# A change to a kernel

A Trainium2 kernel in Tile. Each change is traced through the code before it is run; then its result is given, and at the end why.

## The kernel

This version passes the check below. Parts that the changes do not touch are left out, as marked.

~~~python
from contextlib import ExitStack
import concourse.bass as bass
import concourse.tile as tile
from concourse import mybir
from concourse._compat import with_exitstack
# ... lines 6 to 11 stand in the diff
P = 128
HEADS = 16
HD = 64
EMB = 128
INNER = HEADS * HD
NC = INNER // P
DH = 341
FCH = [(0, 128), (128, 128), (256, 85)]
W = 32
NW = P // W
EPS = 1e-5
NEG = -1e30
LAG_PV = 2
LAG_T = 3
NVEC = 9
@with_exitstack
def body(ctx: ExitStack, tc: tile.TileContext, a, out: bass.AP):
    nc = tc.nc
    x = a["x"]
    B, S, _ = x.shape
    L = a["wqkv"].shape[0]
# ... lines 33 to 39 stand in the diff
    vp = stage1.enter_context(tc.tile_pool(name="vp", bufs=8))
    atp = stage1.enter_context(tc.tile_pool(name="atp", bufs=9))
    psum = stage1.enter_context(tc.tile_pool(name="psum", bufs=2, space=bass.MemoryType.PSUM))
    def pst(tag, bufs=2):
        return psum.tile([P, 512], F32, tag=tag, name=f"ps_{tag}", bufs=bufs)
    def tmpt(n=S):
        return tmp.tile([P, n], F32, tag="tmp", name="tmp_t")
    mm = nc.tensor.matmul
    ident = const.tile([P, P], F32, tag="ident", name="ident")
    make_identity(nc, ident)
    avg = const.tile([P, P], F32, tag="avg", name="avg")
    nc.vector.memset(avg, 1.0 / EMB)
    hsel = const.tile([P, 2], F32, tag="hsel", name="hsel")
    nc.vector.memset(hsel, 0.0)
    nc.vector.memset(hsel[0:HD, 0:1], 1.0)
    nc.vector.memset(hsel[HD:P, 1:2], 1.0)
    tabs = const.tile([P, NT, 4, HD], F32, tag="tabs", name="tabs")
    band = const.tile([P, 2, 2 * W], BF16, tag="band", name="band")
    ident16 = const.tile([P, P], BF16, tag="ident16", name="ident16")
# ... lines 59 to 73 stand in the diff
        xc = tmpt()
        nc.vector.tensor_tensor(xc, inT, mean[:, :S], ALU.subtract)
        sq = tmpt()
        nc.scalar.activation(sq, xc, AF.Square)
        var = pst("proj")
        for t in range(NT):
            mm(var[:, t : t + 1], lhsT=sq[:, t * P : (t + 1) * P], rhs=avg[:, 0:1], start=True, stop=True)
        rs = small.tile([P, NT], F32, tag="rs", name="rs")
        nc.vector.tensor_scalar(rs, var[:, 0:NT], EPS, None, ALU.add)
        nc.scalar.activation(rs, rs, AF.Sqrt)
        nc.vector.reciprocal(rs, rs)
        bc = pst("proj")
        for t in range(NT):
            nc.tensor.transpose(bc[:, t * P : (t + 1) * P], rs[:, t : t + 1].to_broadcast([P, P]), ident)
        nc.vector.tensor_tensor(outT, xc, bc[:, :S], ALU.mult)
        if g is not None:
            nc.vector.tensor_scalar(outT, outT, g, b, ALU.mult, ALU.add)
    def v_tile(xT_cols, wv, rows):
        vt = vp.tile([P, HEADS, HD + 1], F32, tag="v", name="v_t")
        nc.gpsimd.memset(vt[0:rows, :, HD : HD + 1], 1.0)
        for j in range(2):
            pv = pst("proj")
            mm(pv[0:rows, :], lhsT=xT_cols, rhs=wv[:, j * 512 : (j + 1) * 512], start=True, stop=True)
            dst = vt[0:rows, j * 8 : (j + 1) * 8, 0:HD]
            src = pv[0:rows, :].rearrange("p (h d) -> p h d", d=HD)
            if j == 0:
                nc.scalar.copy(dst, src)
            else:
                nc.vector.tensor_copy(dst, src)
        return vt
    def normalise(o):
        ov = o[:, 0 : 2 * (HD + 1)].rearrange("p (h d) -> p h d", d=HD + 1)
        rden = small.tile([P, 2, 1], F32, tag="rden", name="rden")
        nc.vector.reciprocal(rden, ov[:, :, HD : HD + 1])
        on = small.tile([P, 2, HD], F32, tag="on", name="on")
        nc.vector.tensor_tensor(on, ov[:, :, 0:HD], rden.to_broadcast([P, 2, HD]), ALU.mult)
        return on
    def attention(softmax, pv, side, first=()):
        items = [(c, t) for c in range(NC) for t in range(NT)]
        n = len(items)
        probs, ons, attnT = {}, {}, []
        at = None
        done = 0
        for k in range(n + LAG_T):
            if k < n:
                probs[k] = softmax(*items[k])
            if k < len(first):
                first[k]()
            while done < len(side) and done * n < (k + 1) * len(side):
                side[done]()
                done += 1
            if 0 <= k - LAG_PV < n:
                ons[k - LAG_PV] = normalise(pv(*items[k - LAG_PV], probs.pop(k - LAG_PV)))
            if k >= LAG_T:
                c, t = items[k - LAG_T]
                if t == 0:
                    at = pst("at", 1)
                nc.tensor.transpose(
                    at[:, t * P : (t + 1) * P], ons.pop(k - LAG_T).rearrange("p h d -> p (h d)"), ident
                )
                if t == NT - 1:
                    ac = atp.tile([P, S], F32, tag="attnT", name="attnT")
                    nc.vector.tensor_copy(ac, at[:, :S])
                    attnT.append(ac)
        return attnT
    def project_out(attnT, wo_):
        y = pst("proj")
        for c in range(NC):
            mm(y[:, :S], lhsT=wo_[:, c, :], rhs=attnT[c], start=(c == 0), stop=(c == NC - 1))
        return y
    with tc.tile_pool(name="s1", bufs=1) as s1, tc.tile_pool(name="s1r", bufs=3) as s1r:
        wq = s1.tile([P, INNER], F32, tag="wq", name="wq")
        wk = s1.tile([P, INNER], F32, tag="wk", name="wk")
        wv = s1.tile([P, INNER], F32, tag="wv", name="wv")
        wr = s1.tile([P, NC, EMB], F32, tag="wr", name="wr")
        emask = s1.tile([P, NT, S], F32, tag="emask", name="emask")
        xr = [s1.tile([P, NT, EMB], F32, tag=f"xr{b}", name=f"xr{b}") for b in range(B)]
        for b in range(B):
            nc.sync.dma_start(out=xr[b], in_=x[b].rearrange("(t p) e -> p t e", p=P))
        for t_, n_ in ((wv, "wv"), (wq, "wq"), (wk, "wk")):
            nc.scalar.dma_start(out=t_, in_=a[n_])
        nc.sync.dma_start(out=emask, in_=a["emask"])
        nc.sync.dma_start(out=wr, in_=a["wr"].rearrange("(c p) e -> p c e", p=P))
        nc.sync.dma_start(out=vecs, in_=a["vecs"])
        nc.sync.dma_start(out=band, in_=a["band"])
        nc.sync.dma_start(out=ident16, in_=a["ident16"])
        nc.sync.dma_start(out=tabs, in_=a["tabs"])
        x0T, xnT = [], []
        for b in range(B):
            xp = pst("pt")
            for t in range(NT):
                nc.tensor.transpose(xp[:, t * P : (t + 1) * P], xr[b][:, t, :], ident)
            xt = s1.tile([P, S], F32, tag=f"x0T{b}", name=f"x0T{b}")
            nc.scalar.copy(xt, xp[:, :S])
            x0T.append(xt)
        for b in range(B):
            xn = s1.tile([P, S], F32, tag=f"xnT{b}", name=f"xnT{b}")
            layernorm(x0T[b], xn)
            xnT.append(xn)
        def s1_v(b):
            return [v_tile(xnT[b][:, t * P : (t + 1) * P], wv, P) for t in range(NT)]
        def s1_qk(b, c):
            cols = slice(c * P, (c + 1) * P)
            qp = pst("proj")
            mm(qp[:, :S], lhsT=wq[:, cols], rhs=xnT[b], start=True, stop=True)
            qT = s1r.tile([P, S], F32, tag="qT", name="qT")
            nc.scalar.activation(qT, qp[:, :S], AF.Copy, scale=0.125)
            kp = pst("proj")
            mm(kp[:, :S], lhsT=wk[:, cols], rhs=xnT[b], start=True, stop=True)
            kT = s1r.tile([P, S], F32, tag="kT", name="kT")
            nc.scalar.copy(kT, kp[:, :S])
            return qT, kT
        ready = {0: (s1_v(0), {0: s1_qk(0, 0)})}
        for b in range(B):
            vts, qk = ready.pop(b)
            def softmax(c, t, qk=qk):
                qT, kT = qk[c]
                pr = s1r.tile([P, 2, S], F32, tag="pr", name="pr")
                nm = small.tile([P, 2], F32, tag="nm", name="nm")
                for h in range(2):
                    rows = slice(h * HD, (h + 1) * HD)
                    sc = pst("sc")
                    mm(sc[:, :S], lhsT=qT[rows, t * P : (t + 1) * P], rhs=kT[rows, :], start=True, stop=True)
                    nc.vector.tensor_reduce(nm[:, h : h + 1], sc[:, :S], AX.X, ALU.max, negate=True)
                    nc.scalar.activation(pr[:, h, :], sc[:, :S], AF.Exp, bias=nm[:, h : h + 1])
                return pr
            def pv(c, t, pr, vts=vts):
                o = pst("o", 1)
                pts = []
                for h in range(2):
                    pt = pst("pt")
                    for kt in range(NT):
                        nc.tensor.transpose(pt[:, kt * P : (kt + 1) * P], pr[:, h, kt * P : (kt + 1) * P], ident)
                    ptm = s1r.tile([P, S], F32, tag="ptm", name="ptm")
                    nc.vector.tensor_tensor(ptm, pt[:, :S], emask[:, t, :], ALU.mult)
                    pts.append(ptm)
                for h in range(2):
                    for kt in range(NT):
                        mm(
                            o[:, h * (HD + 1) : (h + 1) * (HD + 1)],
                            lhsT=pts[h][:, kt * P : (kt + 1) * P],
                            rhs=vts[kt][:, 2 * c + h, :],
                            start=(kt == 0),
                            stop=(kt == NT - 1),
                        )
                return o
            def step_qk(b_, c_, into):
                into[c_] = s1_qk(b_, c_)
            nothing = lambda: None
            side = []
            for c in range(1, NC):
                side += [lambda c=c, b=b, qk=qk: step_qk(b, c, qk)] + [nothing] * (NT - 1)
            if b + 1 < B:
                nxt = {}
                def step_next(b=b, nxt=nxt):
                    ready[b + 1] = (s1_v(b + 1), nxt)
                    step_qk(b + 1, 0, nxt)
                side += [step_next]
            side += [nothing] * (NC * NT - len(side))
            attnT = attention(softmax, pv, side)
# ... lines 234 to 287 stand in the diff
            scales.unsqueeze(1).to_broadcast([P, NT, 4 * HD]),
# ... lines 289 to 384 stand in the diff
                    )
# ... lines 386 to 461 stand in the diff
            g = tmpt()
            nc.scalar.activation(g[0:fn, :], gp[0:fn, 0, :], AF.Gelu, bias=vecs[0:fn, i, 6 + f : 7 + f])
            u = tmpt()
# ... lines 465 to 488 stand in the diff
        op = one_t()
        for t in range(NT):
            nc.tensor.transpose(op[:, t * P : (t + 1) * P], fin[:, t * P : (t + 1) * P], ident)
        ot = tmpt()
        nc.scalar.copy(ot, op[:, :S])
        nc.sync.dma_start(
            out=out[b].rearrange("(t p) e -> p t e", p=P),
            in_=ot.rearrange("p (t e) -> p t e", e=EMB),
        )
def _constants(n):
    import ml_dtypes
    import numpy as np
    f = np.float32
    half = np.arange(0, HD, 2, dtype=f)
    inv_freq = (f(1.0) / np.power(f(10000.0), half / f(HD))).astype(f)
    t = np.arange(n, dtype=f)
    freqs = (t[:, None] * inv_freq[None, :]).astype(f)
    base = ((half + f(0.4 * HD)) / f(1.4 * HD)).astype(f)
    power = (t - f(n // 2)) / f(W // 2)
    scale = np.power(base[None, :], power[:, None]).astype(f)
    cos, sin = np.cos(freqs), np.sin(freqs)
    inv = (f(1.0) / scale).astype(f)
    nt = n // P
    def by_token(lo, hi):
        return np.concatenate([lo, hi], 1).astype(f).reshape(nt, P, HD).transpose(1, 0, 2)
    tabs = np.stack(
        [
            by_token(cos * scale, cos * scale) * f(8.0),
            by_token(-sin * scale, sin * scale) * f(8.0),
            by_token(cos * inv, cos * inv),
            by_token(-sin * inv, sin * inv),
        ],
        axis=2,
    )
    q = np.arange(W)[:, None]
    k = np.arange(2 * W)[None, :] - W
    seen = (q >= k) & (q <= k + W)
    other = np.tile(np.where(seen, 0.0, NEG), (P // W, 1))
    first = other.copy()
    first[0:W] = np.where(seen & (k >= 0), 0.0, NEG)
    band = np.stack([first, other], 1).astype(ml_dtypes.bfloat16)
    key = np.arange(P)[:, None, None, None] + P * np.arange(nt)[None, None, :, None]
    qry = P * np.arange(nt)[None, :, None, None] + np.arange(P)[None, None, None, :]
    emask = np.where(key > qry, np.exp(-50.0), 1.0).astype(f).reshape(P, nt, n)
    ident16 = np.eye(P).astype(ml_dtypes.bfloat16)
    return {"tabs": tabs, "band": band, "emask": emask, "ident16": ident16}
def kernel(**inputs):
    import numpy as np
    import concourse.bacc as bacc
    from concourse.bass_utils import run_bass_kernel_spmd
    g = {k: np.asarray(v) for k, v in inputs.items()}
    x = g["L0_attn_x"]
    n_layers = g["L0_ffn_Wqkv"].shape[0]
    vecs = np.zeros((P, n_layers, NVEC), np.float32)
    for j, name in ((0, "L0_ffn_ln_g"), (1, "L0_ffn_ln_b"), (2, "L0_ffn_b2")):
        vecs[:, :, j] = g[name].T
    for half in range(2):
        for c, (f0, fn) in enumerate(FCH):
            vecs[:fn, :, 3 + 3 * half + c] = g["L0_ffn_b1"][:, half * DH + f0 : half * DH + f0 + fn].T
    qs, ks = g["L0_ffn_q_scale"], g["L0_ffn_k_scale"]
    swap = lambda s: np.roll(s, -(HD // 2), axis=1)
    scales = np.concatenate([qs, swap(qs), ks, swap(ks)], 1)
    arrays = {
        "x": x,
        "wq": g["L0_attn_Wq"],
        "wk": g["L0_attn_Wk"],
        "wv": g["L0_attn_Wv"],
        "wr": g["L0_attn_Wr"],
        "wqkv": g["L0_ffn_Wqkv"],
        "wo": g["L0_ffn_Wo"],
        "w1": g["L0_ffn_W1"],
        "w2": g["L0_ffn_W2"],
        "vecs": vecs,
        "scales": scales,
        **_constants(x.shape[1]),
    }
    arrays = {k: np.ascontiguousarray(v) for k, v in arrays.items()}
    nc = bacc.Bacc("TRN2", target_bir_lowering=False, num_devices=1)
    aps = {
        k: nc.dram_tensor(f"in_{k}_dram", v.shape, mybir.dt.from_np(v.dtype), kind="ExternalInput").ap()
# ... lines 569 to 575 left out
~~~

## The check

Each version is built for the chip and then run in the instruction-level simulator with its race detector on. The run must end, and the outputs must be finite and agree with the reference within bounds. A version can fail by a data race, a semaphore race, a deadlock, NaN or inf, wrong values, a read of memory that it has not written, or a refusal by the build. The simulator fills memory that was never written with NaN and refuses most reads of bytes that still belong to an earlier tile. Tile gives a tile its slot at its first write; tiles of one tag take their slots in the order in which the code first writes them, while other ready work may be reordered; a deadlock over slots is found when the kernel is built. The race detector takes semaphore waits and drains, with what follows from them, as order. Queue order serves between TensorE's matmuls and transposes, except in the row-tile case below; on another engine it does not order a compute instruction's write after an earlier compute instruction's read, whatever the distance. It also counts as data races, when nothing orders them, two engines on one PSUM bank and 32-partition quadrant, reads included; two matmuls from different row tiles of one tiling mode into one bank and quadrant; and two Pool instructions in which different Q7 cores both read or both write the same 16 partitions, the cores being counted from each operand's start partition. A wait on an engine's compute instruction covers its earlier compute instructions. Most reads of SBUF or PSUM bytes last written under another tensor's name are refused, padding included.

## Change 1, to the kernel above

~~~diff
--- before.py
+++ after.py
@@ -6,6 +6,7 @@
 from concourse.masks import make_identity
 F32 = mybir.dt.float32
 BF16 = mybir.dt.bfloat16
+I32 = mybir.dt.int32
 AF = mybir.ActivationFunctionType
 ALU = mybir.AluOpType
 AX = mybir.AxisListType
@@ -33,7 +34,7 @@
     NT = S // P
     const = ctx.enter_context(tc.tile_pool(name="const", bufs=1))
     res = ctx.enter_context(tc.tile_pool(name="res", bufs=1))
-    wts = ctx.enter_context(tc.tile_pool(name="wts", bufs=2))
+    wts = ctx.enter_context(tc.tile_pool(name="wts", bufs=1))
     tmp = ctx.enter_context(tc.tile_pool(name="tmp", bufs=7))
     small = ctx.enter_context(tc.tile_pool(name="small", bufs=4))
     stage1 = ExitStack()
@@ -59,15 +60,7 @@
     vecs = const.tile([P, L, NVEC], F32, tag="vecs", name="vecs")
     x1T = [res.tile([P, S], F32, tag=f"x1T{b}", name=f"x1T{b}") for b in range(B)]
     def new_xT():
-        return res.tile([P, S], F32, tag="xT", name="xT", bufs=B + 1)
-    def load_attn_weights(i):
-        w = wts.tile([P, 3 * INNER], F32, tag="wqkv", name=f"wqkv{i}")
-        for j in range(3):
-            nc.sync.dma_start(
-                out=w[:, j * INNER : (j + 1) * INNER],
-                in_=a["wqkv"][i, :, j * INNER : (j + 1) * INNER],
-            )
-        return w
+        return res.tile([P, S], F32, tag="xT", name="xT", bufs=B + 2)
     def layernorm(inT, outT, g=None, b=None):
         mean = pst("proj")
         mm(mean[:, :S], lhsT=avg, rhs=inT, start=True, stop=True)
@@ -234,54 +227,52 @@
             y = project_out(attnT, wr)
             nc.vector.tensor_tensor(x1T[b], y[:, :S], x0T[b], ALU.add)
     stage1.close()
-    s2 = ctx.enter_context(tc.tile_pool(name="s2", bufs=2))
-    wts2 = ctx.enter_context(tc.tile_pool(name="wts2", bufs=2))
+    s2 = ctx.enter_context(tc.tile_pool(name="s2", bufs=1))
     ps = ctx.enter_context(tc.tile_pool(name="ps2", bufs=1, space=bass.MemoryType.PSUM))
-    def load_other_weights(i):
-        o = wts2.tile([P, NC, EMB], F32, tag="wo", name=f"wo{i}")
+    def load_part(i, j):
+        w = wts.tile([P, INNER], F32, tag=f"wqkv{j}", name=f"wqkv{j}_{i}")
+        nc.sync.dma_start(out=w, in_=a["wqkv"][i, :, j * INNER : (j + 1) * INNER])
+        return w
+    def load_wo(i):
+        o = wts.tile([P, NC, EMB], F32, tag="wo", name=f"wo{i}")
         nc.sync.dma_start(out=o, in_=a["wo"][i].rearrange("(c p) e -> p c e", p=P))
-        w1 = wts2.tile([P, 2 * DH], F32, tag="w1", name=f"w1_{i}")
+        return o
+    def load_ffn(i):
+        w1 = wts.tile([P, 2 * DH], F32, tag="w1", name=f"w1_{i}")
         nc.sync.dma_start(out=w1, in_=a["w1"][i])
-        w2 = wts2.tile([P, len(FCH), EMB], F32, tag="w2", name=f"w2_{i}")
+        w2 = wts.tile([P, len(FCH), EMB], F32, tag="w2", name=f"w2_{i}")
         for f, (f0, fn) in enumerate(FCH):
             nc.sync.dma_start(out=w2[0:fn, f, :], in_=a["w2"][i, f0 : f0 + fn, :])
-        return o, w1, w2
-    def wide(tag, bufs):
-        return ps.tile([P, 2, 512], F32, tag=tag, name=f"ps_{tag}", bufs=bufs)
+        return w1, w2
     def proj_t():
-        return wide("proj", 2)
+        return ps.tile([P, 2, 512], F32, tag="proj", name="ps_proj", bufs=2)
     def att_t():
-        return wide("att", 1)
+        return ps.tile([P, 2, 512], F32, tag="att", name="ps_att", bufs=1)
     def one_t():
         return ps.tile([P, 512], F32, tag="one", name="ps_one", bufs=2)
-    def layernorm_2(inT, outT, g=None, b=None):
-        mean = one_t()
-        mm(mean[:, :S], lhsT=avg, rhs=inT, start=True, stop=True)
-        xc = tmpt()
-        nc.vector.tensor_tensor(xc, inT, mean[:, :S], ALU.subtract)
-        sq = tmpt()
-        nc.scalar.activation(sq, xc, AF.Square)
-        var = one_t()
-        for t in range(NT):
-            mm(var[:, t : t + 1], lhsT=sq[:, t * P : (t + 1) * P], rhs=avg[:, 0:1], start=True, stop=True)
-        rs = small.tile([P, NT], F32, tag="rs", name="rs")
-        nc.vector.tensor_scalar(rs, var[:, 0:NT], EPS, None, ALU.add)
-        nc.scalar.activation(rs, rs, AF.Sqrt)
-        nc.vector.reciprocal(rs, rs)
-        bc = one_t()
-        for t in range(NT):
-            nc.tensor.transpose(bc[:, t * P : (t + 1) * P], rs[:, t : t + 1].to_broadcast([P, P]), ident)
-        nc.vector.tensor_tensor(outT, xc, bc[:, :S], ALU.mult)
-        if g is not None:
-            nc.vector.tensor_scalar(outT, outT, g, b, ALU.mult, ALU.add)
+    def heads(ap):
+        return ap.rearrange("p (h d) -> p h d", d=HD)
+    def flat(pt):
+        return pt.rearrange("p a n -> p (a n)")
+    def rsqrt(v, n):
+        y = small.tile([P, n], F32, tag=f"y{n}", name="y")
+        t = small.tile([P, n], F32, tag=f"yt{n}", name="yt")
+        ti = t.bitcast(I32)
+        nc.vector.tensor_scalar(ti, v.bitcast(I32), 1, None, ALU.logical_shift_right)
+        nc.vector.tensor_scalar(y.bitcast(I32), ti, -1.0, 1597463007.0, ALU.mult, ALU.add)
+        for k in range(3):
+            nc.gpsimd.tensor_tensor(t, y, y, ALU.mult)
+            nc.gpsimd.tensor_tensor(t, t, v, ALU.mult)
+            nc.gpsimd.tensor_scalar(t, t, -0.5, 1.5, ALU.mult, ALU.add)
+            nc.gpsimd.tensor_tensor(y if k < 2 else v, y, t, ALU.mult)
     def shift_into(dst, src):
         nc.gpsimd.memset(dst[HD:P, 0:1], 0.0)
         nc.gpsimd.tensor_copy(dst[0:HD, :], src[0:HD, :])
         nc.gpsimd.tensor_copy(dst[HD:P, 1:S], src[HD:P, 0 : S - 1])
     def layer_tables(i):
-        scales = wts2.tile([P, 4 * HD], F32, tag="scales", name="scales")
+        scales = s2.tile([P, 4 * HD], F32, tag="scales", name="scales")
         nc.sync.dma_start(out=scales, in_=a["scales"][i : i + 1].to_broadcast([P, 4 * HD]))
-        lt = s2.tile([P, NT, 4, HD], F32, tag="lt", name="lt")
+        lt = s2.tile([P, NT, 4, HD], F32, tag="lt", name="lt", bufs=2)
         nc.gpsimd.tensor_tensor(
             lt.rearrange("p t f d -> p t (f d)"),
             tabs.rearrange("p t f d -> p t (f d)"),
@@ -289,96 +280,145 @@
             ALU.mult,
         )
         return lt
-    def heads(ap):
-        return ap.rearrange("p (h d) -> p h d", d=HD)
-    def flat(pt):
-        return pt.rearrange("p a n -> p (a n)")
-    def rotated(i, b, T, xs, w, lt, ss):
-        out = []
-        for j in range(2):
-            p = proj_t()
-            for a in range(2):
-                c0 = j * INNER + a * 512
-                mm(p[:, a, :], lhsT=xs[:, T * P : (T + 1) * P], rhs=w[:, c0 : c0 + 512], start=True, stop=True)
-            pf = flat(p)
-            sq = s2.tile([P, INNER], F32, tag="t1", name="sq", bufs=3)
-            nc.scalar.activation(sq, pf, AF.Square)
-            nc.vector.tensor_reduce(ss[:, j * HEADS : (j + 1) * HEADS], heads(sq), AX.X, ALU.add)
-            t0 = s2.tile([P, INNER], F32, tag="rot", name="rot", bufs=5)
-            nc.vector.tensor_tensor(
-                heads(t0), heads(pf), lt[:, T, 2 * j].unsqueeze(1).to_broadcast([P, HEADS, HD]), ALU.mult
+    class Unit:
+        def __init__(self, i, b, T):
+            self.i, self.b, self.T = i, b, T
+            self.r = [None, None]
+    def layernorm_steps(state, inT, g=None, b=None):
+        def mean():
+            m = one_t()
+            mm(m, lhsT=avg, rhs=inT(), start=True, stop=True)
+            xc = state["xc"] = tmpt()
+            nc.vector.tensor_tensor(xc, inT(), m, ALU.subtract)
+            sq = state["sq"] = tmpt()
+            nc.scalar.activation(sq, xc, AF.Square)
+        def var():
+            v = one_t()
+            for t in range(NT):
+                mm(v[:, t : t + 1], lhsT=state["sq"][:, t * P : (t + 1) * P], rhs=avg[:, 0:1], start=True, stop=True)
+            rs = state["rs"] = small.tile([P, NT], F32, tag="rs", name="rs")
+            nc.vector.tensor_scalar(rs, v[:, 0:NT], EPS, None, ALU.add)
+            rsqrt(rs, NT)
+        def scale():
+            bc = one_t()
+            for t in range(NT):
+                nc.tensor.transpose(
+                    bc[:, t * P : (t + 1) * P], state["rs"][:, t : t + 1].to_broadcast([P, P]), ident
+                )
+            h = state["h"] = s2.tile([P, S], F32, tag="hT", name="hT", bufs=2)
+            nc.vector.tensor_tensor(h, state["xc"], bc, ALU.mult)
+            if g is not None:
+                nc.vector.tensor_scalar(h, h, g, b, ALU.mult, ALU.add)
+        return mean, var, scale
+    def project(u, j):
+        p = proj_t()
+        for c in range(2):
+            mm(
+                p[:, c, :],
+                lhsT=u.xs[:, u.T * P : (u.T + 1) * P],
+                rhs=wpart[j][:, c * 512 : (c + 1) * 512],
+                start=True,
+                stop=True,
             )
-            t1 = s2.tile([P, INNER], F32, tag="t1", name="t1", bufs=3)
-            half = HD // 2
-            nc.vector.tensor_tensor(
-                t1.rearrange("p (h t d) -> p h t d", t=2, d=half),
-                pf.rearrange("p (h t d) -> p h t d", t=2, d=half)[:, :, ::-1, :],
-                lt[:, T, 2 * j + 1]
-                .rearrange("p (t d) -> p t d", t=2)
-                .unsqueeze(1)
-                .to_broadcast([P, HEADS, 2, half]),
-                ALU.mult,
-            )
-            nc.gpsimd.tensor_tensor(t0, t0, t1, ALU.add)
-            out.append(t0)
-        return out
-    def windows_of_v(T, xs, w, vw, vw_next):
-        p = proj_t()
-        for a in range(2):
-            c0 = 2 * INNER + a * 512
-            mm(p[:, a, :], lhsT=xs[:, T * P : (T + 1) * P], rhs=w[:, c0 : c0 + 512], start=True, stop=True)
-        vt = s2.tile([P, 2, NC, HD + 1], F32, tag="vt", name="vt")
+        return flat(p)
+    def square(u, j):
+        u.sq = s2.tile([P, INNER], F32, tag="t1", name="sq", bufs=3)
+        nc.scalar.activation(u.sq, u.p[j], AF.Square)
+    def sum_squares(u, j):
+        if j == 0:
+            u.ss = small.tile([P, 2 * HEADS], F32, tag="ss", name="ss")
+        nc.vector.tensor_reduce(u.ss[:, j * HEADS : (j + 1) * HEADS], heads(u.sq), AX.X, ALU.add)
+    def rotate(u, j):
+        t0 = u.r[j] = s2.tile([P, INNER], F32, tag="rot", name="rot", bufs=6)
+        lt, pf, half = u.lt, u.p[j], HD // 2
+        nc.vector.tensor_tensor(
+            heads(t0), heads(pf), lt[:, u.T, 2 * j].unsqueeze(1).to_broadcast([P, HEADS, HD]), ALU.mult
+        )
+        t1 = u.t1 = s2.tile([P, INNER], F32, tag="t1", name="t1", bufs=3)
+        nc.vector.tensor_tensor(
+            t1.rearrange("p (h t d) -> p h t d", t=2, d=half),
+            pf.rearrange("p (h t d) -> p h t d", t=2, d=half)[:, :, ::-1, :],
+            lt[:, u.T, 2 * j + 1]
+            .rearrange("p (t d) -> p t d", t=2)
+            .unsqueeze(1)
+            .to_broadcast([P, HEADS, 2, half]),
+            ALU.mult,
+        )
+    def add_rotated(u, j):
+        nc.gpsimd.tensor_tensor(u.r[j], u.r[j], u.t1, ALU.add)
+    def inverse_norms(u):
+        nc.vector.tensor_scalar(u.ss, u.ss, 1e-24, None, ALU.max)
+        rsqrt(u.ss, 2 * HEADS)
+    def over_norm(u, j):
+        nc.gpsimd.tensor_tensor(
+            heads(u.r[j]),
+            heads(u.r[j]),
+            u.ss[:, j * HEADS : (j + 1) * HEADS].unsqueeze(2).to_broadcast([P, HEADS, HD]),
+            ALU.mult,
+        )
+    def new_kT():
+        return s2.tile([P, NC, W + P], F32, tag="kT", name="kT", bufs=2)
+    def new_vw():
+        return s2.tile([P, NW, NC, HD + 1], F32, tag="vw", name="vw", bufs=4)
+    def v_windows(u, nxt):
+        vt = s2.tile([P, 2, NC, HD + 1], F32, tag="vt", name="vt", bufs=2)
         nc.gpsimd.memset(vt[:, :, :, HD : HD + 1], 1.0)
-        src = flat(p).rearrange("p (c a d) -> p a c d", a=2, d=HD)
-        for a in range(2):
-            nc.scalar.copy(vt[:, a, :, 0:HD], src[:, a])
+        src = u.p[2].rearrange("p (c a d) -> p a c d", a=2, d=HD)
+        for c in range(2):
+            nc.scalar.copy(vt[:, c, :, 0:HD], src[:, c])
+        if u.T == 0:
+            u.vw = new_vw()
+            for c in range(2):
+                nc.gpsimd.memset(u.vw[c * HD : c * HD + W, 0], 0.0)
+        if nxt is not None:
+            nxt.vw = new_vw()
         for j in range(NW):
             rows = slice(j * W, (j + 1) * W)
-            for a in range(2):
-                nc.sync.dma_start(out=vw[a * HD + W : (a + 1) * HD, j], in_=vt[rows, a])
-                to = vw[a * HD : a * HD + W, j + 1] if j + 1 < NW else None
-                if to is None and vw_next is not None:
-                    to = vw_next[a * HD : a * HD + W, 0]
-                if to is not None:
-                    nc.sync.dma_start(out=to, in_=vt[rows, a])
-    def transposed(r, dst, col0):
+            for c in range(2):
+                nc.sync.dma_start(out=u.vw[c * HD + W : (c + 1) * HD, j], in_=vt[rows, c])
+                if j + 1 < NW:
+                    nc.sync.dma_start(out=u.vw[c * HD : c * HD + W, j + 1], in_=vt[rows, c])
+                elif nxt is not None:
+                    nc.sync.dma_start(out=nxt.vw[c * HD : c * HD + W, 0], in_=vt[rows, c])
+    def transposed(src, g, dst, col0):
+        tp = one_t()
+        for c in range(4):
+            nc.tensor.transpose(
+                tp[:, c * P : (c + 1) * P], src[:, (4 * g + c) * P : (4 * g + c + 1) * P], ident
+            )
+        nc.scalar.copy(dst[:, 4 * g : 4 * g + 4, col0 : col0 + P], tp.rearrange("p (c t) -> p c t", c=4))
+    def transpose_q(u):
+        u.qT = s2.tile([P, NC, P], F32, tag="qT", name="qT", bufs=1)
         for g in range(2):
-            tp = one_t()
-            for c in range(4):
-                nc.tensor.transpose(
-                    tp[:, c * P : (c + 1) * P], r[:, (4 * g + c) * P : (4 * g + c + 1) * P], ident
-                )
-            nc.scalar.copy(dst[:, 4 * g : 4 * g + 4, col0 : col0 + P], tp.rearrange("p (c t) -> p c t", c=4))
-    def attend(T, qr, kr, rn, kT, kT_next, vw, wo_, xt, xn):
-        for j, r in ((0, qr), (1, kr)):
-            nc.gpsimd.tensor_tensor(
-                heads(r),
-                heads(r),
-                rn[:, j * HEADS : (j + 1) * HEADS].unsqueeze(2).to_broadcast([P, HEADS, HD]),
-                ALU.mult,
-            )
-        qT = s2.tile([P, NC, P], F32, tag="T", name="qT", bufs=5)
-        transposed(qr, qT, 0)
-        transposed(kr, kT, W)
-        if kT_next is not None:
-            nc.gpsimd.tensor_copy(kT_next[:, :, 0:W], kT[:, :, P : P + W])
+            transposed(u.r[0], g, u.qT, 0)
+    def transpose_k(u):
+        if u.T == 0:
+            u.kT = new_kT()
+            nc.gpsimd.memset(u.kT[:, :, 0:W], 0.0)
+        for g in range(2):
+            transposed(u.r[1], g, u.kT, W)
+    def carry_k(u, nxt):
+        if nxt is not None:
+            nxt.kT = new_kT()
+            nc.gpsimd.tensor_copy(nxt.kT[:, :, 0:W], u.kT[:, :, P : P + W])
+    def scores(u):
         sc = att_t()
-        for a in range(2):
+        for c in range(2):
             mm(
-                sc[:, a, :],
+                sc[:, c, :],
                 lhsT=ident16,
-                rhs=band[:, min(T, 1)].unsqueeze(1).to_broadcast([P, NC, 2 * W]),
+                rhs=band[:, min(u.T, 1)].unsqueeze(1).to_broadcast([P, NC, 2 * W]),
                 start=True,
                 stop=False,
                 skip_group_check=True,
             )
         for c in range(NC):
             for j in range(NW):
-                for a in range(2):
+                for h in range(2):
                     mm(
-                        sc[j * W : (j + 1) * W, a, c * 2 * W : (c + 1) * 2 * W],
-                        lhsT=qT[a * HD : (a + 1) * HD, c, j * W : (j + 1) * W],
-                        rhs=kT[a * HD : (a + 1) * HD, c, j * W : (j + 2) * W],
+                        sc[j * W : (j + 1) * W, h, c * 2 * W : (c + 1) * 2 * W],
+                        lhsT=u.qT[h * HD : (h + 1) * HD, c, j * W : (j + 1) * W],
+                        rhs=u.kT[h * HD : (h + 1) * HD, c, j * W : (j + 2) * W],
                         start=False,
                         stop=True,
                         skip_group_check=True,
@@ -386,76 +426,69 @@
         s3 = sc.rearrange("p a (c n) -> p a c n", n=2 * W)
         mx = small.tile([P, 2, NC], F32, tag="mx", name="mx")
         nc.vector.tensor_reduce(mx, s3, AX.X, ALU.max)
-        pr = s2.tile([P, NC, 2, 2 * W], F32, tag="pr", name="pr")
-        nc.vector.tensor_tensor(pr.rearrange("p c a n -> p a c n"), s3, mx.unsqueeze(3).to_broadcast([P, 2, NC, 2 * W]), ALU.subtract)
-        prf = pr.rearrange("p c a n -> p (c a n)")
-        nc.scalar.activation(prf, prf, AF.Exp)
-        pT = s2.tile([P, NC, P], F32, tag="T", name="pT", bufs=5)
-        on = s2.tile([P, NC, 2, HD], F32, tag="on", name="on", bufs=1)
+        u.pr = s2.tile([P, NC, 2, 2 * W], F32, tag="pr", name="pr", bufs=2)
+        nc.vector.tensor_tensor(
+            u.pr.rearrange("p c a n -> p a c n"), s3, mx.unsqueeze(3).to_broadcast([P, 2, NC, 2 * W]), ALU.subtract
+        )
+    def exponents(u):
+        u.prf = u.pr.rearrange("p c a n -> p (c a n)")
+        nc.scalar.activation(u.prf, u.prf, AF.Exp)
+    def transpose_p(u):
+        u.pT = s2.tile([P, NC, P], F32, tag="pT", name="pT", bufs=2)
         for g in range(2):
-            tp = one_t()
-            for c in range(4):
-                nc.tensor.transpose(tp[:, c * P : (c + 1) * P], prf[:, (4 * g + c) * P : (4 * g + c + 1) * P], ident)
-            nc.scalar.copy(pT[:, 4 * g : 4 * g + 4].rearrange("p c t -> p (c t)"), tp)
+            transposed(u.prf, g, u.pT, 0)
+    def times_v(u, g):
+        if g == 0:
+            u.on = s2.tile([P, NC, 2, HD], F32, tag="on", name="on", bufs=1)
+        o = att_t()
+        for c in range(4):
+            for j in range(NW):
+                for h in range(2):
+                    mm(
+                        o[j * W : (j + 1) * W, h, c * (HD + 1) : (c + 1) * (HD + 1)],
+                        lhsT=u.pT[h * HD : (h + 1) * HD, 4 * g + c, j * W : (j + 1) * W],
+                        rhs=u.vw[h * HD : (h + 1) * HD, j, 4 * g + c, :],
+                        start=True,
+                        stop=True,
+                    )
+        ov = o[:, :, 0 : 4 * (HD + 1)].rearrange("p a (c d) -> p a c d", d=HD + 1)
+        rden = small.tile([P, 2, 4, 1], F32, tag="rden", name="rden")
+        nc.vector.reciprocal(rden, ov[:, :, :, HD : HD + 1])
+        nc.vector.tensor_tensor(
+            u.on[:, 4 * g : 4 * g + 4].rearrange("p c a d -> p a c d"),
+            ov[:, :, :, 0:HD],
+            rden.to_broadcast([P, 2, 4, HD]),
+            ALU.mult,
+        )
+    def transpose_o(u):
+        u.aT = s2.tile([P, NC, P], F32, tag="aT", name="aT", bufs=2)
         for g in range(2):
-            o = att_t()
-            for c in range(4):
-                for j in range(NW):
-                    for a in range(2):
-                        mm(
-                            o[j * W : (j + 1) * W, a, c * (HD + 1) : (c + 1) * (HD + 1)],
-                            lhsT=pT[a * HD : (a + 1) * HD, 4 * g + c, j * W : (j + 1) * W],
-                            rhs=vw[a * HD : (a + 1) * HD, j, 4 * g + c, :],
-                            start=True,
-                            stop=True,
-                        )
-            ov = o[:, :, 0 : 4 * (HD + 1)].rearrange("p a (c d) -> p a c d", d=HD + 1)
-            rden = small.tile([P, 2, 4, 1], F32, tag="rden", name="rden")
-            nc.vector.reciprocal(rden, ov[:, :, :, HD : HD + 1])
-            nc.vector.tensor_tensor(
-                on[:, 4 * g : 4 * g + 4].rearrange("p c a d -> p a c d"),
-                ov[:, :, :, 0:HD],
-                rden.to_broadcast([P, 2, 4, HD]),
-                ALU.mult,
+            transposed(u.on.rearrange("p c a d -> p (c a d)"), g, u.aT, 0)
+    def project_out_2(u):
+        y = u.y = one_t()
+        for c in range(NC):
+            mm(y[:, 0:P], lhsT=wo_w[0][:, c, :], rhs=u.aT[:, c, :], start=(c == 0), stop=(c == NC - 1))
+    def residual(u):
+        if u.T == 0:
+            u.xn = new_xT()
+        else:
+            u.xn = units[u.n - 1].xn
+        cols = slice(u.T * P, (u.T + 1) * P)
+        nc.vector.tensor_tensor(u.xn[:, cols], u.y[:, 0:P], xT[u.b][:, cols], ALU.add)
+        if u.T + 1 == NT:
+            xT[u.b] = u.xn
+    class Ffn:
+        def __init__(self, i, b):
+            self.i, self.b, self.us, self.st = i, b, [], {}
+            self.mean, self.var, self.scale = layernorm_steps(
+                self.st, lambda: self.xs, vecs[:, i, 0:1], vecs[:, i, 1:2]
             )
-        aT = s2.tile([P, NC, P], F32, tag="T", name="aT", bufs=5)
-        transposed(on.rearrange("p c a d -> p (c a d)"), aT, 0)
-        y = one_t()
-        for c in range(NC):
-            mm(y[:, 0:P], lhsT=wo_[:, c, :], rhs=aT[:, c, :], start=(c == 0), stop=(c == NC - 1))
-        cols = slice(T * P, (T + 1) * P)
-        nc.vector.tensor_tensor(xn[:, cols], y[:, 0:P], xt[:, cols], ALU.add)
-    def new_kT():
-        return s2.tile([P, NC, W + P], F32, tag="kT", name="kT", bufs=2)
-    def new_vw():
-        return s2.tile([P, NW, NC, HD + 1], F32, tag="vw", name="vw", bufs=3)
-    def attention_layer(i, b, w, wo_, lt):
-        xs = s2.tile([P, S], F32, tag="xs", name="xs")
-        shift_into(xs, xT[b])
-        xn = new_xT()
-        kT, vw = new_kT(), new_vw()
-        nc.gpsimd.memset(kT[:, :, 0:W], 0.0)
-        for a in range(2):
-            nc.gpsimd.memset(vw[a * HD : a * HD + W, 0], 0.0)
-        for T in range(NT):
-            last = T + 1 == NT
-            kT_next, vw_next = (None, None) if last else (new_kT(), new_vw())
-            ss = small.tile([P, 2 * HEADS], F32, tag="ss", name="ss")
-            q, k = rotated(i, b, T, xs, w, lt, ss)
-            windows_of_v(T, xs, w, vw, vw_next)
-            nc.vector.tensor_scalar(ss, ss, 1e-24, None, ALU.max)
-            nc.scalar.activation(ss, ss, AF.Sqrt)
-            nc.vector.reciprocal(ss, ss)
-            attend(T, q, k, ss, kT, kT_next, vw, wo_, xT[b], xn)
-            kT, vw = kT_next, vw_next
-        xT[b] = xn
-    def ffn_layer(i, b, w1, w2):
-        xs = tmpt()
-        shift_into(xs, xT[b])
-        h = s2.tile([P, S], F32, tag="hT", name="hT")
-        layernorm_2(xs, h, vecs[:, i, 0:1], vecs[:, i, 1:2])
-        us = []
-        for f, (f0, fn) in enumerate(FCH):
+        def shift(self):
+            self.xs = tmpt()
+            shift_into(self.xs, xT[self.b])
+        def chunk(self, f):
+            i, (f0, fn), h = self.i, FCH[f], self.st["h"]
+            w1 = ffn_w[0][0]
             gp = proj_t()
             mm(gp[0:fn, 0, :], lhsT=w1[:, DH + f0 : DH + f0 + fn], rhs=h, start=True, stop=True)
             mm(gp[0:fn, 1, :], lhsT=w1[:, f0 : f0 + fn], rhs=h, start=True, stop=True)
@@ -465,24 +498,126 @@
             nc.vector.scalar_tensor_tensor(
                 u[0:fn, :], gp[0:fn, 1, :], vecs[0:fn, i, 3 + f : 4 + f], g[0:fn, :], ALU.add, ALU.mult
             )
-            us.append(u)
-        y = one_t()
-        for f, (f0, fn) in enumerate(FCH):
-            mm(y, lhsT=w2[0:fn, f, :], rhs=us[f][0:fn, :], start=(f == 0), stop=(f == len(FCH) - 1))
-        xn = new_xT()
-        nc.vector.scalar_tensor_tensor(xn, y, vecs[:, i, 2:3], xT[b], ALU.add, ALU.add)
-        xT[b] = xn
-    xT = []
+            self.us.append(u)
+        def out(self):
+            w2 = ffn_w[0][1]
+            y = one_t()
+            for f, (f0, fn) in enumerate(FCH):
+                mm(y, lhsT=w2[0:fn, f, :], rhs=self.us[f][0:fn, :], start=(f == 0), stop=(f == len(FCH) - 1))
+            xn = new_xT()
+            nc.vector.scalar_tensor_tensor(xn, y, vecs[:, self.i, 2:3], xT[self.b], ALU.add, ALU.add)
+            xT[self.b] = xn
+            if self.b + 1 == B and self.i + 1 < L:
+                ffn_w[0] = load_ffn(self.i + 1)
+    units = [Unit(i, b, T) for i in range(L) for b in range(B) for T in range(NT)]
+    for n, u in enumerate(units):
+        u.n = n
+    wpart = [load_part(0, j) for j in range(3)]
+    wo_w = [load_wo(0)]
+    ffn_w = [load_ffn(0)]
+    xT = [None] * B
+    def unit(n):
+        return units[n] if 0 <= n < len(units) else None
+    def follower(u):
+        return units[u.n + 1] if u.T + 1 < NT else None
+    def begin(u):
+        if u is None:
+            return
+        if u.T == 0:
+            u.xs = s2.tile([P, S], F32, tag="xs", name="xs", bufs=2)
+            shift_into(u.xs, xT[u.b])
+            if u.b == 0:
+                u.lt = layer_tables(u.i)
+            else:
+                u.lt = units[u.n - 1].lt
+        else:
+            u.xs, u.lt = units[u.n - 1].xs, units[u.n - 1].lt
+        u.p = [None] * 3
+    def do_project(u, j):
+        u.p[j] = project(u, j)
+        if u.b + 1 == B and u.T + 1 == NT and u.i + 1 < L:
+            wpart[j] = load_part(u.i + 1, j)
+    def slot(n, ffn):
+        u, prev, nxt, new = unit(n), unit(n - 1), unit(n + 1), unit(n + 2)
+        if u:
+            scores(u)
+        if new:
+            do_project(new, 0)
+            square(new, 0)
+        if u:
+            exponents(u)
+        if prev:
+            project_out_2(prev)
+            if prev.b + 1 == B and prev.T + 1 == NT and prev.i + 1 < L:
+                wo_w[0] = load_wo(prev.i + 1)
+        if new:
+            sum_squares(new, 0)
+        if prev:
+            residual(prev)
+        if ffn and n % NT == 0:
+            ffn.shift()
+        if new:
+            rotate(new, 0)
+            do_project(new, 2)
+            v_windows(new, follower(new))
+        if u:
+            transpose_p(u)
+        if new:
+            add_rotated(new, 0)
+            do_project(new, 1)
+            square(new, 1)
+        if u:
+            times_v(u, 0)
+        if new:
+            sum_squares(new, 1)
+        if nxt:
+            transpose_q(nxt)
+        if u:
+            times_v(u, 1)
+        if ffn and n % NT == 1:
+            ffn.var()
+        if ffn and n % NT == 2:
+            ffn.chunk(0)
+        if new:
+            inverse_norms(new)
+            over_norm(new, 0)
+        if nxt:
+            transpose_k(nxt)
+        if new:
+            rotate(new, 1)
+            add_rotated(new, 1)
+            over_norm(new, 1)
+        if nxt:
+            carry_k(nxt, follower(nxt))
+        if ffn:
+            if n % NT == 0:
+                ffn.mean()
+            if n % NT == 1:
+                ffn.scale()
+            if n % NT == 2:
+                ffn.chunk(1)
+                ffn.chunk(2)
+            if n % NT == 3:
+                ffn.out()
+        begin(unit(n + 3))
+        if u:
+            transpose_o(u)
     for b in range(B):
+        st = {}
+        steps = layernorm_steps(st, lambda b=b: x1T[b])
+        for s_ in steps:
+            s_()
         t_ = new_xT()
-        layernorm_2(x1T[b], t_)
-        xT.append(t_)
-    for i in range(L):
-        w, (wo_, w1, w2) = load_attn_weights(i), load_other_weights(i)
-        lt = layer_tables(i)
-        for b in range(B):
-            attention_layer(i, b, w, wo_, lt)
-            ffn_layer(i, b, w1, w2)
+        nc.vector.tensor_copy(t_, st["h"])
+        xT[b] = t_
+    with tc.manual_schedule():
+        begin(units[0])
+        ffn = None
+        for n in range(-2, len(units) + NT):
+            if n >= NT and n % NT == 0:
+                prev = units[n - 1]
+                ffn = Ffn(prev.i, prev.b)
+            slot(n, ffn)
     for b in range(B):
         fin = tmpt()
         nc.vector.tensor_tensor(fin, x1T[b], xT[b], ALU.add)
~~~

### Trace

1. Hunks in order.
- `I32` is added. `wts` goes to bufs=1, `xT` to `B + 2`, and the one-piece `wqkv` loader goes.
- `s2` goes to bufs=1 with explicit counts, and `wts2` goes. Weights become tags `wqkv0..2`, `wo`, `w1`, `w2`. PSUM stays `proj` 2x2 banks, `att` 1x2, `one` 2x1.
- `rsqrt` replaces Sqrt plus reciprocal in stage 2, with tags `y{n}`, `yt{n}`.
- `rotated`, `windows_of_v` and `attend` become small functions on `Unit`. Tags: `rot` 6, `t1` 3, `kT` 2, `vw` 4, `qT` 1, `pr` 2, `pT` 2, `on` 1, `aT` 2.
- `Ffn` is split into steps. `slot(n, ffn)` interleaves units n-1, n, n+1, n+2 under `tc.manual_schedule()`.

2. Space. `mm(m, ..., rhs=inT())` fills 512 columns, so S=512 and NT=4.
New s2 in bytes: vw 4x8320=33280, vt 8320, pr 8192, pT 8192, on 4096, aT 8192, hT 4096, qT 4096, kT 2x5120=10240, xs 4096, rot 24576, t1 12288, lt 8192, scales 1024. The sum is 138880.
wts is about 20.7 KB, tmp 14336, small about 4.5 KB, const about 5.7 KB, and res 2048(2B+2).
The earlier version held about 192.3 KB + 2048(2B+1) and fitted in about 212,800, so B is at most 4. At B=4 the new total is about 204.5 KB, some 8 KB under the limit.
PSUM is 4+2+2=8 banks.

3. Program order of the names. `begin(units[0])` sets xs, lt and p. Slot -2 has new=unit 0: it projects, squares, rotates, makes windows and normalises, then runs `begin(unit(1))`. Slot -1 has nxt=0: `transpose_q`, `transpose_k`, `carry_k`. Slot 0 runs `scores(units[0])`. Each attribute is set before it is read. At slot len(units), u is None and prev is the last unit; its residual precedes `ffn.shift()`. The range ends at len+3, where `ffn.out()` runs.

4. Does a new layer read `xT[b]` too early? Group m begins in slot n with n+3=4m, so n=4m-3. The FFN of group m-B ends in slot 4(m-B)+7. This must be below 4m-3, so 4B > 10 and B is at least 3. With B=4 it ends at 4m-9, well before. With B=2 it would end at 4m-1, after `shift_into(u.xs, xT[u.b])` had taken the pre-FFN state. B comes from the input's shape, which is not printed. This stays open; only B at most 4 is known.

5. xT slots. At slot 4m+3 live tiles are the B current ones, the attention output being formed for group m, and the FFN output of group m-1: B+2 in all. Would strict rotation block? For B=4 the order is X0..X3, A0, A1, F0, A2, F1. F1 in slot 11 would meet X2, which is read until slot 12. The earlier version with B+1 would already have met a live X1 at A1, so slots come from a free pool, and X1's is free by then. Closed.

6. `vw`, bufs=4. `v_windows(new, follower(new))` in slot n first writes n+3's tile, while n, n+1 and n+2 live: four. Tile n-1 was last read by `times_v` in slot n-1. At T=0, `u.vw = new_vw()` is n+2's and the follower's is n+3's, again four. Coverage: upper halves for j=0..3, lower halves for j+1=1..3, and index 0 from the previous unit or the memset. The ones column comes with `vt`, memset before its DMAs. No byte is left unwritten.

7. `kT`, bufs=2. `carry_k(nxt, ...)` in slot n allocates n+2's while n+1's lives; n's had its last read in `scores(u)` at the slot's head. At a boundary, `transpose_k` makes n+1's with its 0:W memset, then the carry makes n+2's: still two. `qT`, bufs=1: `scores(u)` reads it before `transpose_q(nxt)` writes it.

8. `proj`, bufs=2: p0, p2, p1, then gp of chunk 0 in slots with n%4==2. p1 takes p0's slot after `rotate(new, 0)`, and gp0 takes p2's after `v_windows`. p1 lives until `rotate(new, 1)`, and chunks 1 and 2 come after that. `one`: y lives from `project_out_2` to `residual` with no `one` tile between. `att`: sc is read inside `scores`, each o inside `times_v`. Every wait points backwards in program order.

9. Other tags. `rot`: two per unit from slot n-2 to n-1, at most four of six. `t1`: sq dies at `sum_squares`, t1 at `add_rotated`. `aT` lives one slot further, with two buffers. `on` is read by `transpose_o` before the next `times_v(u, 0)`. `tmp`: xs, xc, sq, three g and three u make nine over seven slots, but xs is dead after `mean`, sq after `var` and xc after `scale`. Fits.

10. Weights at bufs=1. `wpart[j] = load_part(...)` follows the layer's last matmul on part j, `load_wo` follows the last `project_out_2`, and `load_ffn` follows the last `out`. The next layer's reads come later in the code, under the new names.

11. `rsqrt`. The shift is a bit-vector op on int32 views, and the Trainium skill's page on DVE scalar operands says such shifts are exact on the 32-bit lane. Then `-1.0, 1597463007.0` runs in fp32: the integers round by tens of units, a tiny relative error in the seed. Three Newton steps from about 3.4% reach fp32 precision. For `ss` clamped at 1e-24, y is near 1e12 and y*y near 1e24, both finite. At k=2 it writes `v`, as the callers expect. All Pool operands are SBUF; the variance leaves PSUM through VectorE first. Tile orders the Vector-to-Pool steps because the bitcast names the same tile.

12. PSUM row tiles. In `scores` and `times_v` row tile h writes only bank h, so two row tiles never share a bank and quadrant. The band matmul opens both banks with start=True and all later ones use start=False, so the bits hold. `times_v` has start=True for each product, but every region is written once and completely, so cleared bits cost nothing.

13. Pool. `u.vw[c * HD : c * HD + W, 0]` on partitions 64..95 follows the full-width `vt` memset with other cores. The slot's earlier writers are DMAs or the same half-placed memset. `shift_into` writes halves into slots whose earlier users are tracked.

14. Weighing. No slot, bank, name or operand fails on the printed lines. The riskiest new access is `shift_into(u.xs, xT[u.b])` three units ahead, closed by `xT[self.b] = xn` in `Ffn.out` at slot 4m-9 if B=4, with finite wrong values if B were 2. The shape fits a batch of four, so the forecast is a pass, with that reservation.

Verdict before the run: it passes the check (chance of passing: 73 in 100).

### Result

The version passed the check. It also gave the right result on a Trainium2 chip.

## Why change 1 passed

A near version deadlocked:

~~~text
DeadlockException: Deadlock detected!
Tile w1_0_5645 (needed by I-5646, InstDMACopy from kernel.py::242) is waiting for a slot of tag 'w1' of pool 'wts' (bufs=1); all of that tag's slots are held by w1_0_5639.
Tile w2_0_5647 (needed by I-5648, InstDMACopy from kernel.py::245) is waiting for a slot of tag 'w2' of pool 'wts' (bufs=1); all of that tag's slots are held by w2_0_5641.
If the tiles on a line above must be live at the same time, raise bufs= for their tag or give some of them another tag.
  line 707, in kernel: with tile.TileContext(nc) as tc:
~~~

From that version to this one:

~~~diff
--- before.py
+++ after.py
@@ -231,5 +231,5 @@
     ps = ctx.enter_context(tc.tile_pool(name="ps2", bufs=1, space=bass.MemoryType.PSUM))
     def load_part(i, j):
-        w = wts.tile([P, INNER], F32, tag=f"w{j}", name=f"w{j}_{i}")
+        w = wts.tile([P, INNER], F32, tag=f"wqkv{j}", name=f"wqkv{j}_{i}")
         nc.sync.dma_start(out=w, in_=a["wqkv"][i, :, j * INNER : (j + 1) * INNER])
         return w
~~~

The easiest break is in the weight pool, now `bufs=1`. Tiles of one tag share that tag's slots, and `wpart`, `wo_w` and `ffn_w` are all loaded before the first unit. `load_part` uses `tag=f"wqkv{j}"`, while `load_ffn` uses `"w1"` and `"w2"`, so the six resident weights have six tags and one slot each. Reloads follow the last use in code order: `wpart[j] = load_part(u.i + 1, j)` comes after the layer's last projection with part j.

The near version differs in one line, `tag=f"w{j}"`. For j=1 and j=2 that gives `w1` and `w2`, the FFN tags. The message says `w1_0_5645` waits for the slot held by `w1_0_5639`, and `w2_0_5647` for that of `w2_0_5641`. Both loaders can produce the name `w1_0`, but the message places the waiting DMAs at kernel.py lines 242 and 245. Counted from the hunk that starts at line 231, these are the two `dma_start` lines of `load_ffn`. The holders were created earlier, so they are the projection parts of `load_part(0, 1)` and `load_part(0, 2)`, whose matmuls come only after `ffn_w = [load_ffn(0)]`. Under `tc.manual_schedule()` the first FFN's matmuls on `w1` and `w2` stand before the layer's last projections, so the slot cannot be freed before the waiting load. The held slots and the waiting lines come from the message, the clash of the two tags from the code.

The trace in hindsight. The forecast was right. Step 10 decided most: it showed that every reload follows the last read of the old weight. It stopped short of the nearest risk, because it never set the generated tags of `load_part` beside those of `load_ffn`; step 1 only listed them as `wqkv0..2`, `wo`, `w1`, `w2`. The final weighing put the risk on `xT` instead. Steps 2 and 4 rested on the batch size, which is not printed. The pass settles that the pools fit and that the early `shift_into` gives no wrong value at the tested shape. Step 5 inferred slot choice from a free pool; the pass agrees with it.

To carry over. When a change puts weights into a pool with `bufs=1` and builds tags by f-string, write out every generated tag and compare it with the literal tags of the same pool, since two tiles that must be live together under one tag with one slot deadlock at build.
